# A change to a kernel

A Trainium2 kernel in raw Bass. Each change is traced through the code before it is run; then its result is given, and at the end why.

## The inputs

From the reference program:

~~~python
kernel_name = 'mk_adj_ffn_d2_adj_r2_1c24be'
~~~

The reference program's inputs, by name, type and shape:

~~~text
x: float32 [4096, 128]
adj: float32 [4096, 4096]
L0_gnn_W_in1: float32 [128, 256]
L0_gnn_b_in1: float32 [256]
L0_gnn_W_out1: float32 [256, 256]
L0_gnn_b_out1: float32 [256]
L0_gnn_W_self1: float32 [128, 256]
L0_gnn_b_self1: float32 [256]
L0_gnn_g1: float32 [256]
L0_gnn_be1: float32 [256]
L0_gnn_W_in2: float32 [256, 128]
L0_gnn_b_in2: float32 [128]
L0_gnn_W_out2: float32 [128, 128]
L0_gnn_b_out2: float32 [128]
L0_gnn_W_self2: float32 [256, 128]
L0_gnn_b_self2: float32 [128]
L0_gnn_g2: float32 [128]
L0_gnn_be2: float32 [128]
L0_ffn_gate_w: float32 [128, 8]
L0_ffn_gate_b: float32 [8]
L0_ffn_w1: float32 [8, 128, 512]
L0_ffn_b1: float32 [8, 512]
L0_ffn_w2: float32 [8, 512, 128]
L0_ffn_b2: float32 [8, 128]
L1_gnn_W: float32 [128]
L1_ffn_route_id: int32 [64]
L1_ffn_Wi: float32 [256, 128]
L1_ffn_bi: float32 [256]
L1_ffn_Wr: float32 [2, 16, 256, 256]
L1_ffn_br: float32 [2, 16, 256]
L1_ffn_Ws: float32 [2, 1, 256, 256]
L1_ffn_bs: float32 [2, 1, 256]
L1_ffn_Wo: float32 [128, 256]
L1_ffn_bo: float32 [128]
~~~

## The kernel

This version passes the check below. Parts that the changes do not touch are left out, as marked.

~~~python
from contextlib import ExitStack
import concourse.bass as bass
from concourse import mybir
F32 = mybir.dt.float32
BF16 = mybir.dt.bfloat16
I8 = mybir.dt.int8
I32 = mybir.dt.int32
U32 = mybir.dt.uint32
ALU = mybir.AluOpType
ACT = mybir.ActivationFunctionType
AX = mybir.AxisListType
ds = bass.ds
P = 128
N = 4096
D = 128
DH = 256
NT = N // P
BT = 4
BW = BT * P
NB = N // BW
HT = NT // 2
HALF = HT * BW
# ... lines 23 to 27 left out
CAP = -(-5 * N // (4 * E1))
# ... lines 29 to 39 left out
SEG = N // 64
SB = BW // SEG
KH = DH // P
L2 = 2
SH = SB // 2
NG = L2 * SB // SH
# ... lines 46 to 57 left out
CW = 2048
NC = HALF // CW
def build(nc, A, out):
    ctx = ExitStack()
    with ctx:
# ... lines 63 to 71 left out
        w_d = nc.dram_tensor("w_d", [L2 * E2, P, KH * DH], F32).ap()
        ring = [[sb(f"ring{s}{h}", [P, HALF]) for h in range(2)] for s in range(2)]
        S = sb("S", [P, NT * D])
        U = sb("U", [P, NT * D])
        R = sb("R", [P, NT * D])
        ident = sb("ident", [P, P])
# ... lines 78 to 84 left out
        w_s = W[:, 0:L2 * KH * DH]
# ... lines 86 to 115 left out
        at = 7 * BW + BT * ROW
# ... lines 117 to 130 left out
        at = 0
# ... lines 132 to 137 left out
        at = 7 * BW
# ... lines 139 to 145 left out
        e_y = [R[:, CAP * i:CAP * (i + 1)] for i in range(2)]
        e_lim, e_sub = [R[:, CAP * (2 + i):CAP * (3 + i)] for i in range(2)]
        e_odd = R[:, CAP * 4:CAP * 5].bitcast(I32)
        e_tags = [R[:, CAP * 5 + 2 * CT * i:CAP * 5 + 2 * CT * (i + 1)].rearrange("p (t c) -> p t c", t=CT, c=2) for i in range(2)]
# ... lines 150 to 156 left out
        b_r = part(at + KH, L2 * KH * E2)
        at += KH + L2 * KH * E2
        b_s = part(at, L2 * KH)
        w_g = part(at + L2 * KH, 1)
        at += L2 * KH + 1
        route_sb = part(at, N // SEG)[0:1].bitcast(I32)
        assert at + N // SEG <= WORK
        F2_INPUTS = [(w_i, "WiT"), (w_o, "WoT"), (b_o, "bo_bc"), (b_i, "bi"), (b_r, "br"), (b_s, "bs"),
                     (w_g, "gnn_W"), (route_sb[:, :], "route")]
        oT, x3_even, hn3, hT3, ob = [part(BW * i, BW) for i in range(5)]
        x3_odd = part(at + N // SEG, BW)
        assert at + N // SEG + BW <= WORK
        def x3_of(k):
            return (x3_even, x3_odd)[k % 2]
        h_b = part(5 * BW, KH * BW)
        h_a = U[:, 0:KH * BW]
        wst = [ring[0][1][:, KH * DH * i:KH * DH * (i + 1)] for i in range(L2 * SB)]
        SLICE = 4
        NS = L2 * E2 // SLICE
        def slice_of(i):
            l, c = i // (NS // L2), i % (NS // L2)
            return ring[0][l][:, c * SLICE * KH * DH:(c + 1) * SLICE * KH * DH].rearrange("p (e n) -> p e n", e=SLICE, n=KH * DH)
        STORED = ((), (), (0,), (1,), (2, 3), (4,), (5, 6), (7,))
        HC = D // 2
        NQ = NT // 2
        QP = NQ // 4
        SW = BW // 2
        tf = [ring[0][0][:, NQ * HC * i:NQ * HC * (i + 1)] for i in range(4)]
        T1, T2, T3, T4n = [v.rearrange("p (q c) -> p q c", q=NQ, c=HC) for v in tf]
        def form_buffer(v):
            return v.rearrange("p (q c) -> p q c", q=QP, c=SW)
        at = 4 * NQ * HC
        S1 = [form_buffer(ring[0][0][:, at + QP * SW * i:at + QP * SW * (i + 1)]) for i in range(2)]
        at += 2 * QP * SW
        S2 = [form_buffer(ring[0][0][:, at + QP * SW * i:at + QP * SW * (i + 1)]) for i in range(2)]
        at = KH * BW + 2 * BW
# ... lines 193 to 197 left out
        def parts(qq):
            v = ring[1][qq // 2][:, qq % 2 * QUART:(qq % 2 + 1) * QUART].rearrange("p (q j i c) -> p q j i c", q=QP, j=2, i=2, c=SW)
            return v[:, :, 0, 0, :], v[:, :, 1, 0, :], v[:, :, 0, 1, :], v[:, :, 1, 1, :]
        rows_of = S.rearrange("p (q j d c) -> p q j d c", q=NQ, j=2, d=2, c=HC)
        B11, B12, B21, B22 = rows_of[:, :, 0, 0, :], rows_of[:, :, 0, 1, :], rows_of[:, :, 1, 0, :], rows_of[:, :, 1, 1, :]
        SPLIT = range(1, NB)
        def quarters_done(b, qq):
            return 3 + (b - 1) * 4 + qq + 1
        def group_rows(g, m):
            at = m * BW + g * SH % SB * SEG
            return (h_b, h_a)[g * SH // SB][:, at:at + SH * SEG]
        HW = BW // 2
        H2 = BT // 2
        def turned(k, g, pair, m):
            if k == NB:
                return (T, PA)[g % 2][m][:, pair * P:(pair + 1) * P]
            return T[g % 2][:, (pair * KH + m) * P:(pair * KH + m + 1) * P]
        b_last = small[:, 48:48 + L2 * KH * SB].rearrange("p (lm s) -> p lm s", lm=L2 * KH, s=SB)
        raw = [U[:, KH * BW + BW * i:KH * BW + BW * (i + 1)] for i in range(2)]
        mv3 = e_rows[0][:, 0:2 * NT]
        rstd3, nm3, ve3 = [e_rows[0][:, NT * i:NT * (i + 1)] for i in range(2, 5)]
        def tiles(ap, n=BT, w=D):
            return ap.rearrange("p (t d) -> p t d", t=n, d=w)
        sel = R[:, BW:BW + 1]
        identb = R[:, BW + 4:BW + 4 + P // 2].bitcast(BF16)
        empties = R[:, BW + 128:BW + 128 + BW // 2].bitcast(BF16)
        fill = U[:, 0:10 * ROW]
        t_at = 1536
        t_in1T = R[:, t_at:t_at + 256]
        t_out1 = R[:, t_at + 256:t_at + 768]
        t_in2T = R[:, t_at + 768:t_at + 1024]
        t_out2 = R[:, t_at + 1024:t_at + 1152]
        t_bin2 = R[:, t_at + 1152:t_at + 1280]
        t_bs2 = R[:, t_at + 1280:t_at + 1408]
        t_s1 = R[:, t_at + 1408:t_at + 1664]
        t_bin1 = R[:, t_at + 1664:t_at + 1664 + KH]
        t_b1 = R[0:2, t_at - 256:t_at]
        t_in1d = R[:, t_at - 512:t_at - 256]
        minus = R[:, t_at - 640:t_at - 512]
        at_last = R[0:2, t_at - 768:t_at - 640]
        WEIGHTS = ((R[:, t_at:t_at + 1664 + KH], "first_weights"), (t_b1, "first_biases"), (b_us[:, D:2 * D], "b_out2_bc"),
# ... lines 239 to 246 left out
        PA = [pb(f"PA{i}", [P, BW]) for i in range(2)]
        SR = pb("SR", [P, BW])
        SM = pb("SM", [P, BW])
        T = [pb(f"T{i}", [P, BW]) for i in range(2)]
        O = [pb(f"O{i}", [P, BW]) for i in range(2)]
        HB = [PA[0], PA[1], SR, SM]
        LB = [SR, SM, O[0], O[1]]
        YB = [O[0], O[1], T[0]]
# ... lines 255 to 338 left out
        s_agg3 = sem("s_agg3")
# ... lines 340 to 345 left out
        s_oT = sem("s_oT")
        s_oTt = sem("s_oTt")
# ... lines 348 to 353 left out
        s_h0p = sem("s_h0p")
# ... lines 355 to 358 left out
        s_wg = [sem(f"s_wg{g}") for g in range(NG)]
        s_wu = sem("s_wu")
        s_l = sem("s_l")
# ... lines 362 to 369 left out
        s_out = sem("s_out")
        s_stored = sem("s_stored")
        s_fin2 = sem("s_fin2")
        def load_quarter(eng, M, b, slot, q):
            at = q % 2 * QUART
            eng.dma_start(ring[slot][q // 2][:, at:at + QUART],
                          M[ds(b, 1), :, q * QUART:(q + 1) * QUART].rearrange("o p n -> (o p) n")).then_inc(s_ring[slot][q], 16)
# ... lines 377 to 394 left out
        def store_half(eng, h):
            n = BT // 2
            at = (NB - 1) * BT + h * n
            eng.dma_start(out_t[:, at:at + n, :], tiles(ob[:, h * n * D:(h + 1) * n * D], n)).then_inc(s_last[h], 16)
        block = ctx.enter_context(nc.Block())
        @block.sync
        def _(sp):
            def load_x(c):
                lo, hi = XPARTS[c]
                sp.dma_start(S[:, lo * D:hi * D], A["x_cols"][:, lo * D:hi * D]).then_inc(s_xin[c], 16)
            def load_eighth(n):
                wide = QUART // 2
                done = s_ring[slot_of(0)][n // 2] if n % 2 else s_half[n // 2]
                sp.dma_start(ring[slot_of(0)][n // 4][:, n % 4 * wide:(n % 4 + 1) * wide],
                             adjc[ds(blk(0), 1), :, n * wide:(n + 1) * wide].rearrange("o p n -> (o p) n")).then_inc(done, 16)
# ... lines 410 to 441 left out
            def block_inputs(j, slot):
                sp.wait_ge(s_clean2, j - 1)
                alone(sp)
                sp.dma_start(thr2[slot][:, :], thr_d[ds(j, 1), :].to_broadcast([P, BW])).then_inc(s_thr2[slot], 16)
            def load_xb(j):
                sp.wait_ge(s_x1, j + 1)
                alone(sp)
                sp.dma_start(tiles(xb), x_t[:, ds(j * BT, BT), :]).then_inc(s_xb, 16)
# ... lines 450 to 479 left out
            def load_weights(e, par):
                sp.dma_start(e_w1[par], A["w1"][ds(e, 1)].rearrange("o p f -> (o p) f")).then_inc(s_ein[par], 16)
                sp.dma_start(e_w2[par], A["w2"][ds(e, 1)].rearrange("o p f -> (o p) f")).then_inc(s_ein[par], 16)
                sp.dma_start(e_b1[par], A["b1"][ds(e, 1)].rearrange("o p f -> (o p) f")).then_inc(s_ein[par], 16)
                sp.dma_start(e_b2[par], A["b2_bc"][ds(e, 1)].rearrange("o p f -> (o p) f")).then_inc(s_ein[par], 16)
# ... lines 485 to 487 left out
            for n, q in enumerate(ORDER2):
# ... lines 489 to 493 left out
                sp.dma_start(ring[0][q // 2][:, at:at + QUART], A["Wr"][q // 2, :, at:at + QUART]).then_inc(s_ring[0][q], 16)
            sp.wait_ge(s_sc, 16 * NT)
            def load_rows(e, par):
                sp.dma_start(tiles(e_rows[par], CT, ROW), disp_t[:, ds(e * CT, CT), :]).then_inc(s_rin[par], 16)
# ... lines 498 to 516 left out
            for c, (lo, hi) in enumerate(CHUNKS):
                sp.dma_start(tiles(R[:, lo * D:hi * D], hi - lo), y_t[:, lo:hi, :]).then_inc(s_yin[c], 16)
            def load_group(k, g):
                if k > 1:
                    sp.wait_ge(s_wu, (k - 2) * (L2 * SB) + (g + 1) * SH)
                    alone(sp)
                for n in range(g * SH, (g + 1) * SH):
                    l, s = n // SB, n % SB
                    e = sp.value_load(route_sb[0:1, ds((k - 1) * SB + s, 1)], min_val=0, max_val=E2 - 1)
                    sp.dma_start(wst[n], w_d[ds(e + l * E2, 1)].rearrange("o p n -> (o p) n")).then_inc(s_wg[g], 16)
            def refill3(b, q):
# ... lines 528 to 531 left out
                else:
                    sp.wait_ge(s_agg3, 1)
# ... lines 534 to 554 left out
            for g in range(NG):
                load_group(NB, g)
            sp.wait_ge(s_out, NB + 1)
# ... lines 558 to 563 left out
        def _(act):
            def check(k, q):
# ... lines 566 to 573 left out
                for col in range(q * NC // 2, (q + 1) * NC // 2):
                    src = ring[slot][col // NC][:, col % NC * CW:(col % NC + 1) * CW]
                    act.drain()
                    last = nc.scalar.activation(junk, src, ACT.Gelu, scale=GELU_SCALE, accum_out=csum[slot][:, col:col + 1])
                if q == 3:
                    last.then_inc(s_cnt, 1)
            def evac_hT(k):
                act.wait_ge(s_hTp, k + 1)
                nc.scalar.copy(hT[k % 2], T[0][:, :]).then_inc(s_hT, 1)
            def normalise(k):
                act.wait_ge(s_rstd, k + 1)
                alone(act)
                for t in range(BT):
                    zt = z1[:, t * DH:(t + 1) * DH]
                    last = nc.scalar.activation(zt, zt, ACT.Identity, bias=nm[:, t:t + 1], scale=rstd[:, t:t + 1])
                last.then_inc(s_z, 1)
            def relu_h1(k):
# ... lines 591 to 593 left out
                for f in range(KH):
                    last = nc.scalar.activation(h1T[:, f * BW:(f + 1) * BW], T[f][:, :], ACT.Relu,
                                                bias=gb1[:, KH + f:KH + f + 1], scale=gb1[:, f:f + 1])
# ... lines 597 to 611 left out
            def step2(k, slot, rnd, prev, nxt):
# ... lines 613 to 616 left out
                nc.scalar.copy(p2T, PA[1 - slot][:, :]).then_inc(s_p2, 1)
                act.wait_ge(s_hn2p, k)
                nc.scalar.copy(hnT, T[1][:, :]).then_inc(s_hn2T, 1)
                if k == NB:
                    act.wait_ge(s_shift, 1)
                    for t in range(BT):
                        at = (NB - 1) * BW + t * D
                        last = nc.scalar.activation(rows[:, t * ROW:t * ROW + D], S[:, at:at + D], ACT.Identity,
                                                    bias=placed[:, BT + t:BT + t + 1], scale=rstd[:, t:t + 1])
# ... lines 626 to 629 left out
            def expert(e, par):
                act.wait_ge(s_xTp, e + 1)
                nc.scalar.copy(e_xT[:, 0:BW], T[0][:, :])
                nc.scalar.copy(e_xT[:, BW:CAP], T[1][:, 0:CAP - BW]).then_inc(s_xT, 1)
# ... lines 634 to 651 left out
            for c, (lo, hi) in enumerate(CHUNKS):
                if c >= FIRST:
                    act.wait_ge(s_rstd3, c + 1)
                    alone(act)
                    for t in range(lo, hi):
                        last = nc.scalar.activation(S[:, t * D:(t + 1) * D], R[:, t * D:(t + 1) * D], ACT.Identity,
                                                    bias=nm3[:, t:t + 1], scale=rstd3[:, t:t + 1])
                    last.then_inc(s_hid2, 1)
            def last_inputs():
                for h in range(2):
                    act.wait_ge(s_hn3p, NB + h)
                    nc.scalar.copy(hT3[:, h * HW:(h + 1) * HW], T[h][:, h * HW:(h + 1) * HW]).then_inc(s_hT3, 1)
                for h in range(2):
                    act.wait_ge(s_h0p, NB + h)
                    for m in range(KH):
                        last = nc.scalar.activation(h_a[:, m * BW + h * HW:m * BW + (h + 1) * HW], O[h][:, m * HW:(m + 1) * HW],
                                                    ACT.Relu, bias=b_i[:, m:m + 1])
                    last.then_inc(s_h0, 1)
                for g in range(NG):
                    act.wait_ge(s_la, g + 1)
# ... lines 672 to 677 stand in the diff
                        e = act.value_load(route_sb[0:1, ds((NB - 1) * SB + s, 1)], min_val=0, max_val=E2 - 1)
                        last = nc.scalar.copy(b_last[:, :, s:s + 1], b_r.rearrange("p (lm e) -> p lm e", lm=L2 * KH, e=E2)[:, :, ds(e, 1)])
                    last.then_inc(s_bl, 1)
                    return
# ... lines 682 to 690 stand in the diff
                for m in range(KH):
                    last = nc.scalar.activation(h_a[:, m * BW:(m + 1) * BW], O[m][:, :], ACT.Relu, bias=b_i[:, m:m + 1])
                last.then_inc(s_h0, 1)
                for n in range(L2 * SB):
                    l, s = n // SB, n % SB
                    dst = (h_b, h_a)[l]
# ... lines 697 to 702 stand in the diff
                        alone(act)
                    for m in range(KH):
                        src = turned(k, n // SH, s % SH // 2, m)[:, s % 2 * SEG:(s % 2 + 1) * SEG]
                        last = nc.scalar.activation(dst[:, m * BW + s * SEG:m * BW + (s + 1) * SEG], src, ACT.Relu,
                                                    bias=b_r[:, ds(e + (l * KH + m) * E2, 1)])
                    if s % SH == SH - 1:
                        last.then_inc(s_l, 1)
            peeled(act, step3, lambda k: step3(k, 0, 0, True, False))
            act.wait_ge(s_out, NB + 2)
            alone(act)
            store_half(act, 1)
        @block.gpsimd
        def _(pool):
            nc.gpsimd.memset(ident[:, :], 0.0)
# ... lines 717 to 720 left out
            nc.gpsimd.affine_select(out=ident[:, :], in_=ident[:, :], compare_op=ALU.not_equal, fill=1.0, base=0,
# ... lines 722 to 725 left out
            def inv_sqrt(n, var, s_in, at_in, s_out, nth, ve=ve, rstd=rstd):
# ... lines 727 to 731 left out
                nc.gpsimd.tensor_tensor(rstd[:, 0:n], ve[:, 0:n], neg_half[:, 0:1].to_broadcast([P, n]), ALU.pow).then_inc(s_out, 1)
# ... lines 733 to 739 left out
            nc.gpsimd.affine_select(out=minus, in_=ident[:, :], compare_op=ALU.not_equal, fill=-1.0, base=-LAST,
                                    pattern=[[0, P]], channel_multiplier=1)
            pool.drain()
            nc.gpsimd.tensor_copy(identb, ident[:, :])
# ... lines 744 to 758 left out
            def own_T2(k):
# ... lines 760 to 764 left out
                nc.gpsimd.tensor_tensor(R[:, at], R[:, at], own, ALU.add).then_inc(s_own, 1)
# ... lines 766 to 811 left out
            def store_rows(k):
                pool.wait_ge(s_out, k + 1)
                alone(pool)
                nc.gpsimd.dma_start(out_t[:, ds((k - 1) * BT, BT), :], tiles(ob)).then_inc(s_stored, 16)
            def add_bias(k, normed):
                pool.wait_ge(s_hn3, normed)
                alone(pool)
                nc.gpsimd.tensor_tensor(tiles(x3_of(k)), tiles(x3_of(k)), b_o.unsqueeze(1).to_broadcast([P, BT, D]), ALU.add).then_inc(s_x3b, 1)
# ... lines 820 to 831 left out
        def _(dve):
# ... lines 833 to 846 left out
            def normalise_x(c):
                dve.wait_ge(s_rstd0, c + 1)
                alone(dve)
                for t in range(*XPARTS[c]):
                    tile = S[:, t * D:t * D + LAST]
                    last = nc.vector.tensor_scalar(tile, tile, mv0[:, 2 * t:2 * t + 1], rstd0[:, t:t + 1], ALU.subtract, ALU.mult)
                last.then_inc(s_hn, 1)
            def moments_x(c):
# ... lines 855 to 857 left out
                for t in range(lo, hi):
                    nc.vector.bn_stats(st0[:, 6 * t:6 * t + 6], S[:, t * D:(t + 1) * D])
# ... lines 860 to 863 left out
                nc.vector.memset(tiles(S[:, lo * D:hi * D], hi - lo)[:, :, LAST:D], 1.0)
# ... lines 865 to 869 left out
            def mask_block(slot, th, tmp):
                for h in range(2):
                    with dve.Fori(0, HT) as t:
                        piece = ring[slot][h][:, ds(t * BW, BW)]
# ... lines 874 to 893 left out
            def row_of_sums(src):
                nc.vector.transpose(fix_turn, src)
# ... lines 896 to 910 left out
            def masked_products(k):
# ... lines 912 to 918 left out
                with dve.Fori(0, D) as d:
                    nc.vector.memset(fix_acc, 0.0)
                    dve.drain()
                    for h in range(2):
                        with dve.Fori(0, HT) as t:
                            nc.vector.scalar_tensor_tensor(fix_acc, ring[slot_of(k)][h][:, ds(t * BW, BW)],
                                                           S[:, ds(t * D + d + h * HT * D, 1)], fix_acc, ALU.mult, ALU.add)
                            dve.drain()
                    row_of_sums(fix_acc)
                    nc.vector.scalar_tensor_tensor(aT, fix_acc, ident[:, ds(d, 1)], aT, ALU.mult, ALU.add)
                    dve.drain()
                nc.vector.tensor_scalar(SR[:, :], fix_acc, 0.0, None, ALU.is_le)
# ... lines 931 to 965 left out
            def self_rows(k):
                for u in range(2):
# ... lines 968 to 970 left out
                    nc.vector.tensor_copy(z1[:, some], O[u][:, :]).then_inc(s_zpre, 1)
# ... lines 972 to 985 left out
            def layer2_inputs(k):
                dve.drain()
                for u in range(2):
                    dve.wait_ge(s_u2, k * 2 + u + 1)
                    alone(dve)
                    src = O[u].rearrange("p (t c) -> p t c", t=2, c=2 * D)
# ... lines 992 to 998 left out
            def aggregate(k):
                dve.wait_ge(s_agg, k + 1)
                alone(dve)
                nc.vector.tensor_copy(aT, PA[k % 2][:, :]).then_inc(s_raw, 1)
# ... lines 1003 to 1008 left out
            def fold_weights():
# ... lines 1010 to 1021 left out
                nc.vector.tensor_copy(b_us[:, 0:D], O[1][:, 2 * D:3 * D]).then_inc(s_wready, 1)
# ... lines 1023 to 1067 left out
            def add_branch(k):
# ... lines 1069 to 1073 left out
                for t in range(BT):
                    c = slice(t * D, (t + 1) * D)
                    last = nc.vector.scalar_tensor_tensor(o2[:, c], T[0][:, c], rb4[:, t:t + 1], R[:, ds(j * BW + t * D, D)], ALU.mult, ALU.add)
# ... lines 1077 to 1089 left out
                x1 = S[:, ds(j * BW, BW)]
                nc.vector.scalar_tensor_tensor(x1, o2, 0.0, xb, ALU.max, ALU.add).then_inc(s_x1, 1)
                dve.drain()
            def route(k):
# ... lines 1094 to 1097 left out
                x1 = [S[:, ds(j * BW + t * D, D)] for t in range(BT)]
# ... lines 1099 to 1114 left out
                nc.vector.tensor_tensor(e3(lg), e3(SR[:, 0:BT * E1]), bce(rstd[:, 0:BT]), ALU.mult)
# ... lines 1116 to 1159 left out
            nc.vector.tensor_copy(gsum, SR[:, BT * E1:(BT + 1) * E1])
# ... lines 1161 to 1167 left out
            def self_weights():
                dve.wait_ge(s_wself, 16)
                alone(dve)
                for l in range(L2):
                    for kk in range(KH):
                        diag = w_s[:, (l * KH + kk) * DH + kk * P:(l * KH + kk) * DH + (kk + 1) * P]
                        nc.vector.tensor_tensor(diag, diag, ident[:, :], ALU.add)
# ... lines 1175 to 1183 left out
            nc.vector.memset(small[:, 8:12], 0.0).then_inc(s_out, 1)
            nc.vector.memset(small[:, 12:16], 0.0).then_inc(s_ye, 1)
            nc.vector.memset(small[:, 16:20], 0.0).then_inc(s_oT, 2)
            nc.vector.memset(small[:, 20:24], 0.0).then_inc(s_oTt, 1)
# ... lines 1188 to 1192 left out
            def expert(e, par, rnd):
# ... lines 1194 to 1199 left out
                def scale(n):
# ... lines 1201 to 1220 left out
                if e == E1 - 2:
                    read(0)
                    dve.drain()
                    scale(0)
# ... lines 1225 to 1227 left out
                    scale(1)
                    finite(1)
                elif e < E1 - 1:
                    read(0)
                    dve.drain()
                    scale(0)
                    read(1).then_inc(s_ye, 1)
                    finite(0)
                    scale(1)
                    finite(1)
                else:
                    for n in range(len(LPARTS)):
                        read(n)
                        dve.drain()
                        scale(n)
                        finite(n)
            def add_self(i):
                l = i // (NS // L2)
# ... lines 1246 to 1261 left out
            for l in range(L2):
# ... lines 1263 to 1266 left out
            def add_y(c):
                cols = slice(CHUNKS[c][0] * D, CHUNKS[c][1] * D)
                dve.wait_ge(s_yin[c], 16)
                nc.vector.tensor_tensor(R[:, cols], R[:, cols], S[:, cols], ALU.add)
            def moments_y(c):
# ... lines 1272 to 1274 left out
                for t in range(lo, hi):
                    nc.vector.bn_stats(st6[:, 6 * (t - lo):6 * (t - lo) + 6], R[:, t * D:(t + 1) * D])
# ... lines 1277 to 1286 left out
            for c in range(1, len(CHUNKS)):
                moments_y(c)
                if c == FIRST:
                    for first in range(FIRST):
                        dve.wait_ge(s_rstd3, first + 1)
                        alone(dve)
                        for t in range(*CHUNKS[first]):
                            tc = slice(t * D, (t + 1) * D)
                            last = nc.vector.tensor_scalar(S[:, tc], R[:, tc], mv3[:, 2 * t:2 * t + 1], rstd3[:, t:t + 1], ALU.subtract, ALU.mult)
                        last.then_inc(s_hid, 1)
            def raw_rows(k, g):
                dve.wait_ge(s_wu, (k - 1) * (L2 * SB) + (g + 1) * SH)
                alone(dve)
                if g >= 2:
                    dve.wait_ge(s_rt, (k - 1) * NG + g - 1)
                    alone(dve)
                nc.vector.tensor_copy(raw[g % 2], LB[g][:, :]).then_inc(s_rc, 1)
            def relu_rows(k, g):
                l, s = g * SH // SB, g * SH % SB
                dve.wait_ge(s_rt, (k - 1) * NG + g + 1)
                alone(dve)
                for m in range(KH):
                    src = (T, PA)[g % 2][m][:, 0:SH * SEG]
                    bias = b_last[:, l * KH + m, s:s + SH].unsqueeze(2).to_broadcast([P, SH, SEG])
                    add = nc.vector.tensor_tensor(tiles(group_rows(g, m), SH, SEG), tiles(src, SH, SEG), bias, ALU.add)
                    if m == 0:
                        add.then_inc(s_la, 1)
                dve.drain()
                rows = group_rows(g, KH - 1)
                nc.vector.tensor_scalar(rows, rows, 0.0, None, ALU.max).then_inc(s_lv, 1)
            def last_hn3():
                x3 = x3_of(NB)
                dve.wait_ge(s_agg3, NB)
                alone(dve)
                for h in range(2):
                    at = slice(h * HW, (h + 1) * HW)
                    nc.vector.tensor_scalar(oT[:, at], PA[1][:, at], w_g[:, 0:1], None, ALU.mult).then_inc(s_oT, 1)
                for h in range(2):
# ... lines 1325 to 1334 stand in the diff
                    for t in range(h * H2, (h + 1) * H2):
# ... lines 1336 to 1341 stand in the diff
                    for g in (2 * l, 2 * l + 1):
                        raw_rows(NB, g)
                    for g in (2 * l, 2 * l + 1):
                        relu_rows(NB, g)
            def row_forms():
                nc.vector.tensor_tensor(sel_all[:, 0:HC], ident[:, 0:HC], ident[:, HC:P], ALU.add)
                nc.vector.tensor_tensor(sel_all[:, HC:P], ident[:, 0:HC], ident[:, HC:P], ALU.add)
                nc.vector.tensor_copy(sel_low[:, 0:HC], ident[:, 0:HC])
                nc.vector.tensor_tensor(sel_low[:, HC:P], ident[:, 0:HC], ident[:, HC:P], ALU.add)
                dve.wait_ge(s_wkept, 16 * NS)
                alone(dve)
                dve.wait_ge(s_hid2, len(CHUNKS) - FIRST)
# ... lines 1354 to 1382 left out
            def add_cross(b):
                dve.wait_ge(s_e, b)
                alone(dve)
                nc.vector.tensor_tensor(Fh, PA[0][:, SW:BW], Eh, ALU.add).then_inc(s_f, 1)
                dve.drain()
            def add_outer(b):
                dve.wait_ge(s_quart3, quarters_done(b, 3))
                alone(dve)
                nc.vector.tensor_tensor(Eh[HC:P, :], PA[1][HC:P, SW:BW], Eh[HC:P, :], ALU.add).then_inc(s_ef, 1)
            def aggregate_rows(k):
                x3 = x3_of(k)
                dve.wait_ge(s_oTt, k + 1)
                alone(dve)
                nc.vector.tensor_tensor(x3, T[0][:, :], R[:, ds((k - 1) * BW, BW)], ALU.add).then_inc(s_x3, 1)
                dve.drain()
                stats(lambda t: x3[:, t * D:(t + 1) * D], BT).then_inc(s_mv4, 1)
            def normed(k):
                x3 = x3_of(k)
                dve.wait_ge(s_rstd4, k)
                alone(dve)
                for t in range(BT):
                    c = slice(t * D, (t + 1) * D)
                    last = nc.vector.tensor_scalar(hn3[:, c], x3[:, c], mv8[:, t, 0:1], rstd[:, t:t + 1], ALU.subtract, ALU.mult)
                last.then_inc(s_hn3, 1)
            def out_rows3(k):
                dve.wait_ge(s_x3b, k)
                alone(dve)
                if k > 1:
                    dve.wait_ge(s_stored, (k - 1) * 16)
# ... lines 1412 to 1418 stand in the diff
                    add_outer(k - 1)
                sum_forms(k, 1)
                cross_forms(k, 1)
                second_forms(k, 1)
                third_forms(k, 1)
                aggregate_rows(k)
                if k > 1:
                    out_rows3(k - 1)
                normed(k)
                sum_forms(k, 2)
                cross_forms(k, 2)
                second_forms(k, 2)
# ... lines 1431 to 1460 left out
            for h in range(2):
# ... lines 1462 to 1464 left out
                nc.vector.tensor_tensor(ob[:, at], T[h][:, at], x3_of(NB)[:, at], ALU.add).then_inc(s_out, 1)
            dve.drain()
        @block.tensor
        def _(pe):
            def weight_products():
                pe.wait_ge(s_wprep, 1)
                pe.wait_ge(s_const, 2)
                nc.tensor.matmul(SR[:, 0:DH], minus, t_s1, start=True, stop=False)
                nc.tensor.matmul(SR[:, 0:DH], at_last, t_b1, start=False, stop=True)
                for kk in range(KH):
                    nc.tensor.matmul(O[0][:, 0:DH], t_in1d[:, kk * P:(kk + 1) * P], t_out1[:, kk * DH:(kk + 1) * DH], start=kk == 0, stop=kk == KH - 1)
                for kk in range(KH):
                    nc.tensor.matmul(O[1][:, kk * D:(kk + 1) * D], t_in2T[:, kk * P:(kk + 1) * P], t_out2, start=True, stop=True)
                nc.tensor.matmul(O[1][:, 2 * D:3 * D], t_bin2, t_out2, start=True, stop=True).then_inc(s_wprod, 1)
            def keep_warm(n, moving, bank):
                for _ in range(n):
                    nc.tensor.matmul(bank[:, :], ident[:, :], moving, start=True, stop=True)
# ... lines 1482 to 1486 left out
            def empty_cols(k):
                pe.wait_ge(s_diag, k + 1)
                nc.tensor.matmul(SR[:, :], onesb[:, :], empties, start=True, stop=True).then_inc(s_erow, 1)
# ... lines 1490 to 1492 left out
            def products(X, slot, lo, hi, s_quarter, order=range(NT), bank=None):
                out_T = PA[slot if bank is None else bank]
                for n in range(lo, hi):
                    t = order[n]
                    mm = nc.tensor.matmul(out_T[:, :], X[:, t * D:(t + 1) * D], ring[slot][t // HT][:, (t % HT) * BW:(t % HT + 1) * BW],
                                          start=n == 0, stop=n == NT - 1)
                    if n % QT == QT - 1 and n < NT - 1:
                        mm.then_inc(s_quarter, 1)
                return mm
            def products1(k, lo, hi):
                slot = slot_of(k)
                for t in range(lo, hi):
# ... lines 1505 to 1514 left out
                    mm = nc.tensor.matmul(PA[k % 2][:, :], S[:, t * D:(t + 1) * D], ring[slot][t // HT][:, (t % HT) * BW:(t % HT + 1) * BW],
                                          start=t == 0, stop=t == NT - 1)
                return mm
            def self_rows(k):
                pe.wait_ge(s_wready, 1)
                pe.wait_ge(s_hT, k + 1)
                for t in range(BT):
                    if k > 0 and t % 2 == 0:
                        pe.wait_ge(s_u2u, (k - 1) * 2 + t // 2 + 1)
                    mm = nc.tensor.matmul(O[t // 2][:, t % 2 * DH:(t % 2 + 1) * DH], hT[k % 2][:, t * P:(t + 1) * P], W_s1, start=True, stop=True)
                    if t % 2 == 1:
                        mm.then_inc(s_self, 1)
            def out_rows(k):
                pe.wait_ge(s_aT, k + 1)
                for t in range(BT):
                    if t % 2 == 0:
                        pe.wait_ge(s_zpre, k * 2 + t // 2 + 1)
                    nc.tensor.matmul(O[t // 2][:, t % 2 * DH:(t % 2 + 1) * DH], aT[:, t * P:(t + 1) * P], W_io, start=True, stop=True).then_inc(s_o1, 1)
            def turn_h(k):
# ... lines 1534 to 1537 left out
                for t in range(BT):
                    at = blk(k) * BW + t * P
                    last = nc.tensor.transpose(T[0][:, t * P:(t + 1) * P], S[:, at:at + P], ident[:, :])
                last.then_inc(s_hTp, 1)
            def turn_z(k):
                pe.wait_ge(s_z, k + 1)
                pe.wait_ge(s_hT, min(k + 2, NB))
                for f in range(KH):
                    for t in range(BT):
                        last = nc.tensor.transpose(T[f][:, t * P:(t + 1) * P], z1[:, t * DH + f * P:t * DH + (f + 1) * P], ident[:, :])
                last.then_inc(s_zT, 1)
            def layer2_products(k):
                pe.wait_ge(s_h1T, k + 1)
                for t in range(BT):
                    if t % 2 == 0:
                        pe.wait_ge(s_o1u, k * BT + t + 2)
                    o = O[t // 2][:, (t % 2) * 2 * D:(t % 2 + 1) * 2 * D]
                    for f in range(KH):
                        mm = nc.tensor.matmul(o, h1T[:, f * BW + t * P:f * BW + (t + 1) * P], W_us[:, f, :], start=f == 0, stop=f == KH - 1)
                    if t % 2 == 1:
                        mm.then_inc(s_u2, 1)
# ... lines 1559 to 1570 left out
            for _ in range(WARM):
                nc.tensor.matmul(PA[1][:, 0:P], ident[:, :], ident[:, :], start=True, stop=True)
# ... lines 1573 to 1575 left out
            def tail_a(k):
                pe.wait_ge(s_p2, k + 2)
                pe.wait_ge(s_t2u, k)
                for t in range(BT):
                    last = nc.tensor.transpose(T[0][:, t * P:(t + 1) * P], p2T[:, t * P:(t + 1) * P], ident[:, :])
                last.then_inc(s_t2, 1)
            def tail_b(k):
                pe.wait_ge(s_x1, k + 1)
                for t in range(BT):
                    at = (k - 1) * BW + t * P
                    last = nc.tensor.transpose(T[1][:, t * P:(t + 1) * P], S[:, at:at + P], ident[:, :])
                last.then_inc(s_hn2p, 1)
            def tail_c(k):
                pe.wait_ge(s_hn2T, k)
                for t in range(BT):
                    last = nc.tensor.matmul(SR[:, t * E1:(t + 1) * E1], hnT[:, t * P:(t + 1) * P], wgate[:, :], start=True, stop=True)
# ... lines 1592 to 1598 left out
            def step2(k, slot, rnd, prev, nxt):
                sl = 1 - slot
                if not prev:
# ... lines 1602 to 1612 left out
                    nc.tensor.matmul(SR[:, BT * E1:(BT + 1) * E1], ones[:, :], wgate[:, :], start=True, stop=True).then_inc(s_gsum, 1)
# ... lines 1614 to 1630 left out
            def last2(k):
                tail_a(k)
                keep_warm(6, S[:, 0:BW], PA[0])
                tail_b(k)
                tail_c(k)
                keep_warm(1, S[:, 0:BW], PA[0])
                tail_d(k)
            peeled(pe, step2, last2)
            def turn_rows(par, rnd):
                pe.wait_ge(s_rin[par], rnd * 16 + 16)
                xr = e_rows[par]
                for q in range(CT):
                    bank, c = (T[0], q) if q < BT else (T[1], 0)
                    last = nc.tensor.transpose(bank[:, c * P:(c + 1) * P], xr[:, q * ROW:q * ROW + D], ident[:, :])
                last.then_inc(s_xTp, 1)
            def expert(e, par, rnd, more):
# ... lines 1647 to 1660 left out
                for bank, (lo, hi) in zip(O, EPARTS):
                    for q in range(lo, hi):
                        c = q - lo
                        for f in range(FK):
                            mm = nc.tensor.matmul(bank[:, c * D:(c + 1) * D], e_hm[:, f * CAP + q * P:f * CAP + (q + 1) * P],
                                                  e_w2[par][:, f * D:(f + 1) * D], start=f == 0, stop=f == FK - 1)
                    mm.then_inc(s_yp, 1)
            def last_expert(e, par):
# ... lines 1669 to 1675 left out
                def second(n):
# ... lines 1677 to 1680 left out
                    for q in range(lo, hi):
                        c = q - lo
                        for f in range(FK):
                            mm = nc.tensor.matmul(YB[n][:, c * D:(c + 1) * D], e_hm[:, f * CAP + q * P:f * CAP + (q + 1) * P],
                                                  e_w2[par][:, f * D:(f + 1) * D], start=f == 0, stop=f == FK - 1)
                    mm.then_inc(s_yp, 1)
# ... lines 1687 to 1693 left out
                keep_warm(10, ring[1][0][:, 0:BW], PA[0])
            keep_warm(12, S[:, 0:BW], PA[0])
# ... lines 1696 to 1699 left out
            keep_warm(2, ring[1][0][:, 0:BW], PA[0])
            def products3(k, bank, lo, hi):
                for t in range(lo, hi):
# ... lines 1703 to 1710 left out
                    mm = nc.tensor.matmul(PA[bank][:, :], S[:, t * D:(t + 1) * D], ring[1][t // HT][:, (t % HT) * BW:(t % HT + 1) * BW],
                                          start=t == 0, stop=t == NT - 1)
                    if t % QT == QT - 1 and t < NT - 1:
                        mm.then_inc(s_quart3, 1)
                return mm
            def pair(bank, cols, low, low_in, high, high_in, start=False):
                nc.tensor.matmul(bank[0:HC, cols], low, low_in, start=start, stop=False, skip_group_check=True)
                return nc.tensor.matmul(bank[HC:P, cols], high, high_in, start=start, stop=False, skip_group_check=True)
            def first_pairs(k, qq, lo=0, hi=QP):
# ... lines 1720 to 1722 left out
                for q in range(lo, hi):
                    pair(PA[0], slice(0, SW), B11[:, qq * QP + q, :], q11[:, q, :], T2[:, qq * QP + q, :], S2[c % 2][:, q, :],
                         start=qq == 0 and q == 0)
            def cross_pairs(k, qq):
# ... lines 1727 to 1729 left out
                for q in range(0, QP, 2):
                    mm = pair(PA[0], slice(SW, BW), T3[:, qq * QP + q, :], s3[:, q, :], T3[:, qq * QP + q + 1, :], s3[:, q + 1, :])
                if qq == 3:
                    mm.then_inc(s_cross, 1)
            def right_pairs(k, qq, lo=0, hi=QP):
                c = (k - 1) * 4 + qq
                q22 = parts(qq)[3]
                if qq == 0:
                    pe.wait_ge(s_oT, k + 2)
                pe.wait_ge(s_form, 4 * c + 1)
                for q in range(lo, hi):
                    pair(PA[1], slice(SW, BW), T4n[:, qq * QP + q, :], q22[:, q, :], T1[:, qq * QP + q, :], S1[c % 2][:, q, :],
                         start=qq == 0 and q == 0)
            def left_pairs(k, qq, lo=0, hi=QP):
                c = (k - 1) * 4 + qq
                q12 = parts(qq)[1]
                pe.wait_ge(s_form, 4 * c + 4)
                for q in range(lo, hi):
                    mm = pair(PA[1], slice(0, SW), B21[:, qq * QP + q, :], q12[:, q, :], B22[:, qq * QP + q, :], S4[c % 2][:, q, :])
                if hi == QP:
                    mm.then_inc(s_quart3, 1)
            def select(b):
                pe.wait_ge(s_ef, b)
                for h in range(2):
                    some = slice(h * HC, (h + 1) * HC)
                    nc.tensor.matmul(PA[1][some, SW:BW], sel_all[:, some], Fh, start=False, stop=True, skip_group_check=True)
                for h in range(2):
                    some = slice(h * HC, (h + 1) * HC)
                    mm = nc.tensor.matmul(PA[1][some, 0:SW], sel_low[:, some], Eh, start=False, stop=True, skip_group_check=True)
# ... lines 1759 to 1770 stand in the diff
            def h0_half(h):
                pe.wait_ge(s_hT3, NB + h)
                for m in range(KH):
                    last = nc.tensor.matmul(O[h][:, m * HW:(m + 1) * HW], w_i[:, m * P:(m + 1) * P], hT3[:, h * HW:(h + 1) * HW], start=True, stop=True)
                last.then_inc(s_h0p, 1)
            def turn_sum(k):
                pe.wait_ge(s_oT, k + 2)
                if k > 1:
                    pe.wait_ge(s_l, (k - 1) * NG - 1)
                for t in range(BT):
                    last = nc.tensor.transpose(T[0][:, t * P:(t + 1) * P], oT[:, t * P:(t + 1) * P], ident[:, :])
                last.then_inc(s_oTt, 1)
            def turn_hn3(k):
                pe.wait_ge(s_hn3, k)
                for t in range(BT):
                    last = nc.tensor.transpose(T[1][:, t * P:(t + 1) * P], hn3[:, t * P:(t + 1) * P], ident[:, :])
                last.then_inc(s_hn3p, 1)
            def h0(k):
                pe.wait_ge(s_hT3, k)
                for m in range(KH):
                    for h in range(2):
                        at = m * P + h * HC
                        last = nc.tensor.matmul(O[m][h * HC:(h + 1) * HC, :], w_i[:, at:at + HC], hT3, start=True, stop=True)
                last.then_inc(s_h0p, 1)
            def routed(k, g):
                l, half = g * SH // SB, g % (SB // SH)
# ... lines 1797 to 1803 stand in the diff
                    pe.wait_ge(s_l, (k - 1) * NG + g - SB // SH + 1)
                    if k == NB:
                        pe.wait_ge(s_lv, g - SB // SH + 1)
                pe.wait_ge(s_wg[g], 16 * SH * k)
                for pair in range(SH // 2):
                    s0 = half * SH + 2 * pair
                    n0 = l * SB + s0
                    for kk in range(KH):
                        for c in range(2):
                            s = s0 + c
                            mm = nc.tensor.matmul(LB[g][c * SEG:(c + 1) * SEG, pair * DH:(pair + 1) * DH],
                                                  src[:, kk * BW + s * SEG:kk * BW + (s + 1) * SEG],
                                                  wst[n0 + c][:, kk * DH:(kk + 1) * DH], start=kk == 0, stop=kk == KH - 1)
                            if kk == KH - 1:
                                mm.then_inc(s_wu, 1)
            def turn_routed(k, g):
                pe.wait_ge(s_rc, (k - 1) * NG + g + 1)
                for c in range(SH // 2 * KH):
                    last = nc.tensor.transpose(turned(k, g, c // KH, c % KH), raw[g % 2][:, c * P:(c + 1) * P], ident[:, :])
                last.then_inc(s_rt, 1)
            def out_proj(k):
                if k < NB:
                    pe.wait_ge(s_l, k * NG)
                for t in range(BT):
                    if k == NB and t % 2 == 0:
                        pe.wait_ge(s_l, (k - 1) * NG + 3 + t // 2)
                        pe.wait_ge(s_lv, 3 + t // 2)
# ... lines 1831 to 1837 stand in the diff
            def layer(k, l):
                routed(k, 2 * l)
                routed(k, 2 * l + 1)
            def split_block(k):
                pe.wait_ge(s_tform, 1)
                if k > 1:
                    pe.wait_ge(s_f, k - 1)
                first_pairs(k, 0)
                if k > 1:
                    select(k - 1)
                cross_pairs(k, 0)
                right_pairs(k, 0)
                turn_sum(k)
                if k > 1:
                    out_proj(k - 1)
                left_pairs(k, 0)
# ... lines 1854 to 1856 left out
                cross_pairs(k, 1)
                left_pairs(k, 1, 0, 2)
                h0(k)
                left_pairs(k, 1, 2)
                right_pairs(k, 2)
                layer(k, 0)
                first_pairs(k, 2)
                turn_routed(k, 0)
                turn_routed(k, 1)
                cross_pairs(k, 2)
                left_pairs(k, 2)
                first_pairs(k, 3)
# ... lines 1869 to 1888 stand in the diff
                layer(k, 1)
                turn_routed(k, 2)
                turn_routed(k, 3)
                out_proj(k)
            pe.wait_ge(s_oT, 1)
            products3(0, 1, 0, NT).then_inc(s_agg3, 1)
            for k in SPLIT:
                split_block(k)
            last3(NB)
def kernel(**inputs):
    import numpy as _np
    import concourse.bacc as _bacc
# ... lines 1901 to 1909 left out
    def rep(v):
        return _np.broadcast_to(v.reshape(-1, P).T[:, :, None], (P, v.size // P, P)).reshape(P, -1)
    L = {
        "x": g["x"],
        "adj_cols": cols(g["adj"]),
        "adjT_cols": cols(g["adj"].T),
        "x_cols": g["x"].reshape(NT, P, D).transpose(1, 0, 2).reshape(P, NT * D),
        "first_weights": _np.concatenate([
            by_part(_np.ascontiguousarray(g["L0_gnn_W_in1"].T)).reshape(P, -1), by_part(g["L0_gnn_W_out1"]).reshape(P, -1),
            g["L0_gnn_W_in2"].T, g["L0_gnn_W_out2"], rep(g["L0_gnn_b_in2"]), bc(g["L0_gnn_b_self2"]), g["L0_gnn_W_self1"],
            g["L0_gnn_b_in1"].reshape(KH, P).T], axis=1),
# ... lines 1921 to 1923 left out
        "gb1": _np.concatenate([g["L0_gnn_g1"].reshape(KH, P).T, g["L0_gnn_be1"].reshape(KH, P).T], axis=1),
# ... lines 1925 to 1934 left out
        "WiT": g["L1_ffn_Wi"].T,
        "bi": g["L1_ffn_bi"].reshape(KH, P).T,
        "Wr": g["L1_ffn_Wr"].reshape(L2, E2, DH, KH, P).transpose(0, 4, 1, 3, 2).reshape(L2, P, E2 * KH * DH),
        "br": g["L1_ffn_br"].reshape(L2, E2, KH, P).transpose(3, 0, 2, 1).reshape(P, L2 * KH * E2),
        "WsT": g["L1_ffn_Ws"].reshape(L2, DH, KH, P).transpose(3, 0, 2, 1).reshape(P, L2 * KH * DH),
        "bs": g["L1_ffn_bs"].reshape(L2, KH, P).transpose(2, 0, 1).reshape(P, L2 * KH),
        "WoT": by_part(_np.ascontiguousarray(g["L1_ffn_Wo"].T)).reshape(P, -1),
# ... lines 1942 to 1953 left out
~~~

## The check

Each version is built for the chip and then run in the instruction-level simulator with its race detector on. The run must end, and the outputs must be finite and agree with the reference within bounds. A version can fail by a data race, a semaphore race, a deadlock, NaN or inf, wrong values, a read of memory that it has not written, or a refusal by the build. The simulator fills memory that was never written with NaN and refuses most reads of bytes that still belong to an earlier tile.

## Change 1, to the kernel above

~~~diff
--- before.py
+++ after.py
@@ -672,6 +672,10 @@
                     alone(act)
                     rows = group_rows(g, 0)
                     nc.scalar.activation(rows, rows, ACT.Relu).then_inc(s_l, 1)
+            def scaled_sum(k):
+                act.wait_ge(s_agg3, k)
+                act.wait_ge(s_oTt, k)
+                nc.scalar.activation(oT, PA[1][:, :], ACT.Copy, scale=w_g[:, 0:1]).then_inc(s_oT, 1)
             def step3(k, slot, rnd, prev, nxt):
                 if not prev:
                     for s in range(SB):
@@ -682,9 +686,8 @@
                 if k == NB:
                     last_inputs()
                     return
-                act.wait_ge(s_agg3, k)
-                act.wait_ge(s_oTt, k)
-                nc.scalar.activation(oT, PA[1][:, :], ACT.Copy, scale=w_g[:, 0:1]).then_inc(s_oT, 1)
+                if k == 1:
+                    scaled_sum(1)
                 act.wait_ge(s_hn3p, k)
                 nc.scalar.copy(hT3, T[1][:, :]).then_inc(s_hT3, 1)
                 act.wait_ge(s_h0p, k)
@@ -697,6 +700,8 @@
                     if n == SB and k in SPLIT:
                         act.wait_ge(s_cross, k)
                         nc.scalar.copy(Eh, PA[0][:, 0:SW]).then_inc(s_e, 1)
+                    if n == L2 * SB - SH // 2 and k + 1 < NB:
+                        scaled_sum(k + 1)
                     e = act.value_load(route_sb[0:1, ds((k - 1) * SB + s, 1)], min_val=0, max_val=E2 - 1)
                     if s % SH == 0:
                         act.wait_ge(s_rt, (k - 1) * NG + n // SH + 1)
@@ -1325,10 +1330,9 @@
                     at = slice(h * HW, (h + 1) * HW)
                     dve.wait_ge(s_oTt, NB + 1 + h)
                     alone(dve)
-                    nc.vector.tensor_tensor(x3[:, at], T[h][:, at], R[:, ds((NB - 1) * BW + h * HW, HW)], ALU.add)
+                    nc.vector.tensor_tensor(x3[:, at], O[h][:, at], R[:, ds((NB - 1) * BW + h * HW, HW)], ALU.add)
                     dve.drain()
                     stats(lambda t: x3[:, t * D:(t + 1) * D], (h + 1) * H2, h * H2).then_inc(s_mv4, 1)
-                out_rows3(NB - 1)
                 for h in range(2):
                     dve.wait_ge(s_rstd4, NB + h)
                     alone(dve)
@@ -1336,6 +1340,7 @@
                         c = slice(t * D, (t + 1) * D)
                         last = nc.vector.tensor_scalar(hn3[:, c], x3[:, c], mv8[:, t, 0:1], rstd[:, t:t + 1], ALU.subtract, ALU.mult)
                     last.then_inc(s_hn3, 1)
+                out_rows3(NB - 1)
                 dve.wait_ge(s_bl, 1)
                 alone(dve)
                 for l in range(L2):
@@ -1412,7 +1417,7 @@
                     alone(dve)
                 dve.wait_ge(s_fin, k)
                 alone(dve)
-                nc.vector.tensor_tensor(ob, SR[:, :], x3_of(k), ALU.add).then_inc(s_out, 1)
+                nc.vector.tensor_tensor(ob, (PA[0] if k == NB - 1 else SR)[:, :], x3_of(k), ALU.add).then_inc(s_out, 1)
                 dve.drain()
             def split_step(k):
                 if k > 1:
@@ -1759,12 +1764,12 @@
                 mm.then_inc(s_agg3, 1)
             def turn_sum_half(h):
                 pe.wait_ge(s_oT, NB + 2 + h)
-                pe.wait_ge(s_l, (NB - 1) * NG - 1 + h)
                 for t in range(h * H2, (h + 1) * H2):
-                    last = nc.tensor.transpose(T[h][:, t * P:(t + 1) * P], oT[:, t * P:(t + 1) * P], ident[:, :])
+                    last = nc.tensor.transpose(O[h][:, t * P:(t + 1) * P], oT[:, t * P:(t + 1) * P], ident[:, :])
                 last.then_inc(s_oTt, 1)
             def turn_hn3_half(h):
                 pe.wait_ge(s_hn3, NB + h)
+                pe.wait_ge(s_l, (NB - 1) * NG - 1 + h)
                 for t in range(h * H2, (h + 1) * H2):
                     last = nc.tensor.transpose(T[h][:, t * P:(t + 1) * P], hn3[:, t * P:(t + 1) * P], ident[:, :])
                 last.then_inc(s_hn3p, 1)
@@ -1797,7 +1802,7 @@
                 src = (h_a, h_b)[l]
                 if g == 0:
                     pe.wait_ge(s_h0, k)
-                    pe.wait_ge(s_out, k)
+                    pe.wait_ge(s_out, min(k, NB - 1))
                 elif g == 1 and k == NB:
                     pe.wait_ge(s_h0, NB + 1)
                 if l == 1:
@@ -1831,7 +1836,7 @@
                     for kk in range(KH):
                         for h in range(2):
                             at = kk * BW + t * P + h * HC
-                            mm = nc.tensor.matmul((T[t // 2] if k == NB else SR)[h * HC:(h + 1) * HC, t * D:(t + 1) * D], h_a[:, at:at + HC],
+                            mm = nc.tensor.matmul((T[t // 2] if k == NB else PA[0] if k == NB - 1 else SR)[h * HC:(h + 1) * HC, t * D:(t + 1) * D], h_a[:, at:at + HC],
                                                   w_o[:, kk * D:(kk + 1) * D], start=kk == 0, stop=kk == KH - 1)
                     if t == BT - 1 or k == NB and t == 1:
                         mm.then_inc(s_fin, 1)
@@ -1869,20 +1874,23 @@
                 cross_pairs(k, 3)
                 layer(k, 1)
                 right_pairs(k, 3)
+                if k == NB - 1:
+                    left_pairs(k, 3)
                 turn_routed(k, 2)
                 turn_routed(k, 3)
-                left_pairs(k, 3)
+                if k < NB - 1:
+                    left_pairs(k, 3)
             def last3(k):
                 select(NB - 1)
                 turn_sum_half(0)
                 turn_sum_half(1)
-                out_proj(NB - 1)
-                keep_warm(1, S[:, 0:BW], PA[0])
+                keep_warm(3, S[:, 0:BW], PA[1])
                 turn_hn3_half(0)
-                keep_warm(1, S[:, 0:BW], PA[0])
+                keep_warm(1, S[:, 0:BW], PA[1])
                 turn_hn3_half(1)
                 h0_half(0)
                 h0_half(1)
+                out_proj(NB - 1)
                 layer(k, 0)
                 turn_routed(k, 0)
                 turn_routed(k, 1)
~~~

### Trace

1. Hunks in the diff's order.
- ACT: new `scaled_sum(k)`, holding the old scaling of PA[1] into `oT` (waits `s_agg3`, `s_oTt`; increments `s_oT`).
- ACT `step3`: the inline scaling is kept only for k = 1.
- ACT loop: at n == 14 with k + 1 < NB, `scaled_sum(k + 1)` is issued.
- DVE `last_hn3`: x3 is formed from O[h], not T[h]. `out_rows3(NB - 1)` moves below the two hn3 halves.
- DVE `out_rows3`: block 7 reads PA[0], not SR.
- PE `turn_sum_half`: writes O[h] and loses the `s_l` wait. `turn_hn3_half` gains that wait.
- PE `routed`: the `s_out` wait is capped at NB - 1 = 7.
- PE `out_proj(7)`: writes PA[0].
- PE block 7: `left_pairs(7, 3)` moves ahead of the two `turn_routed` calls.
- PE `last3`: warm-up goes to PA[1], and `out_proj(NB - 1)` moves behind both `h0_half` calls.

Constants: NB = 8, KH = 2, BW = 512, SB = 8, SH = 4, NG = 4, HW = 256.

2. `scaled_sum` counts. `s_oT` starts at 2 by the memset, and `scaled_sum(1)` brings it to 3, which `turn_sum(1)` awaits (`k + 2`). In `step3(1)` at n = 14, `scaled_sum(2)` needs `s_agg3 >= 2`, which `select(1)` gives in `split_block(2)`, and `s_oTt >= 2`, which `turn_sum(1)` gives. The last early call is in `step3(6)`, for block 7, ending at 9. `step3(7)` issues none, and DVE adds 10 and 11. No call is lost or doubled.

3. Does the early call deadlock? ACT at n = 14 has published `s_l` for groups 0 to 2 only. Before `select(k)`, the printed PE lines wait on `s_tform`, `s_f` and `s_ef`. `s_e` was raised at n = 8, ahead of the call. `turn_sum(k + 1)` wants `s_l >= k * NG - 1`, three groups of block k, already given at n = 11. It writes T[0], while the remaining two activations read T[1] through `turned(k, 3, ...)`. `out_proj(k)`, which wants all four groups, stands after `select(k)`. The waits inside `first_pairs` are left out. On the printed lines there is no cycle.

4. Are PA[1] and `oT` safe? `right_pairs(k + 1, 0)` has `pe.wait_ge(s_oT, k + 2)` with its own k, so PA[1] is rewritten only after the scaling. `oT` is overwritten only after `s_oTt` says the preceding transposes are done. The ACT operands are those of the old instruction, so legality is unchanged.

5. O[h] as target of `turn_sum_half`. Its last users are groups 2 and 3 of block 7, with LB[2] = O[0] and LB[3] = O[1], copied by DVE with `s_rc`. PE passed `turn_routed(7, 3)`, waiting `s_rc >= 28`, before `last3`. The next writer, `h0_half(0)`, waits `s_hT3 >= 8`, which descends from hn3, which DVE issues after both x3 reads. Both sides are closed.

6. T[h] in `turn_hn3_half`: the moved wait gives `s_l >= 27` and 28, covering ACT's reads of T[0] by group 2 and of T[1] by group 3. The removed wait therefore follows its bank.

7. SR and `s_out`. `s_out` begins at 1, and `out_rows3(1)` to `out_rows3(6)` bring it to 7. Since block 7 no longer uses SR, `routed(8, 0)` at 7 covers the last SR read. PA[0] for block 7 is next written by `turn_routed(8, 1)`, which waits for `s_rc` from `raw_rows`, placed after `out_rows3(7)` on DVE. That protects the read of PA[0].

8. Warm-up on PA[1]: `turn_sum_half(1)` waits `s_oT >= 11`, after both DVE reads of PA[1], and the warm-up follows on PE. `left_pairs(7, 3)` earlier only needs `s_form`. The order of those forms on DVE is partly left out, but the raw copies' `s_wu` and `s_rt` waits are already satisfiable, so no printed line makes a cycle.

9. `out_proj(7)` after `h0_half`. What does it read? `h_a[:, at:at + HC]`, block 7's second-layer output, because ACT writes `dst = (h_b, h_a)[l]` with l = 1. Its wait is `s_l >= 28`, so producer to reader is ordered. Who overwrites `h_a` next? In `last_inputs`, ACT runs `act.wait_ge(s_h0p, NB + h)` and then writes `h_a[:, m * BW + h * HW : ...]` with Relu of O[h].

10. By hand: `h0(1)` to `h0(7)` leave `s_h0p` at 7. PE's `h0_half(0)` makes it 8, and ACT may then write `h_a` columns 0:256 and 512:768. PE still has `h0_half(1)` to run, and only then does `out_proj(7)` begin reading columns 0:512 and 512:1024. After `h0_half(1)`, at 9, ACT may write 256:512 and 768:1024 while `out_proj(7)` reads the same bytes.

11. Does another wait close it? ACT's earlier waits in `last_inputs` are `s_hn3p` 8 and 9, both raised by PE before `out_proj(7)`. There is no wait on `s_fin`, `s_out` or any later PE increment ahead of the Relu. PE waits for nothing from ACT that would hold the write back. In the older order `out_proj(7)` preceded `h0_half` on PE; the Trainium skill states that matmuls start and complete in program order, so `s_h0p` then implied its reads were over. That implication is gone, and engines are otherwise ordered only by semaphores. The write-after-read on `h_a` is unordered.

12. Does deadlock come first? `out_rows3(7)` waits `s_fin >= 7`; PE reaches `out_proj(7)` with `s_l` 28 and `s_hT3` 8 and 9 satisfied from hn3, now issued before `out_rows3(7)`. No stall appears.

13. Forecast: the bank moves and counts hold, but the `h_a` overlap between ACT's first-stage Relu of block 8 and PE's `out_proj(7)` lacks any order on every schedule. The race detector should report it. Corrupted rows 3072 to 3583 would be the consequence if the values were compared instead.

Verdict before the run: it fails with a data race (chance of passing: 4 in 100).

### Result

The version failed with a data race.

~~~text
RaceCondition: Single-core race (core 0)
WRITE(U) without proper synchronization with prior op READ(U) which is PE instruction #2616, but this WRITE is only synchronized with PE instructions through #2613.
Prior Instruction I-14225 :  PE Matmult wait:S[s_l]>=28 out=[dt.float32@PA0_set:[[512, 64], [1, 128]]] in=[dt.float32@work_set+3988:[[5696, 128], [1, 128]], dt.float32@U_set:[[4096, 128], [1, 64]]] start_tensor_calc=True stop_tensor_calc=False tile_size=(128, 64) tile_position=(0, 0) 
Current Instruction I-5870 : ACT Activation wait:S[s_h0p]>=8 out=[dt.float32@U_set:[[4096, 128], [1, 256]]] in=[dt.float32@O0_set:[[512, 128], [1, 256]], dt.float32@work_set+4372:[[5696, 128], [1, 1]], 1, 0] func=ActivationFunctionType.Relu 
~~~

## Trying a fix

Step 11 found it: READ(U) is PE #2616, the first `out_proj(7)` matmul (`s_l >= 28`); the WRITE is ACT's Relu under `s_h0p >= 8`, covering PE through #2613. The moved `out_proj(NB - 1)` must again precede `h0_half(0)`; `split_block` already keeps that order.

~~~diff
--- before.py
+++ after.py
@@ -1889,7 +1889,7 @@
                 keep_warm(1, S[:, 0:BW], PA[1])
                 turn_hn3_half(1)
+                out_proj(NB - 1)
                 h0_half(0)
                 h0_half(1)
-                out_proj(NB - 1)
                 layer(k, 0)
                 turn_routed(k, 0)
~~~

Both `s_h0p` 8 and 9 now come from matmuls behind all of `out_proj(7)`, so ACT's writes to `h_a` follow its reads. The projection still stands behind both `turn_hn3_half` calls and still uses PA[0]. Its `s_l >= 28` is already met there, so no wait cycle arises and no count changes. The remaining risk is a second fault hidden behind this race, in later uses of PA[0] or in left-out Pool and DVE lines. Chance of passing: 88 in 100.

The patched version passed the check.

The pass confirms that moving the call removes the reported race, and that no second fault in the left-out lines stops this check; the patched version was not run on a chip. It cures the fault. It takes back one part of the change: `out_proj(NB - 1)` no longer follows `h0_half`, whose matmuls queue behind it, though it stays behind `turn_hn3_half`. An `s_fin >= 7` wait in `last_inputs` before the Relu is another place, untested.

## Why change 1 failed

The deciding rule is that a semaphore wait speaks only for what is ordered before the increments that it needs: where the increment sits on a compute instruction, as here, earlier compute work of the raising engine, and what that engine had itself waited for. The Trainium skill calls unsynced concurrent access between engines a real hazard, so results on a chip could be wrong too; the failing version was not run there. Before the change `out_proj(NB - 1)` stood ahead of both `turn_hn3_half` and `h0_half` on PE, so `s_hn3p` and `s_h0p` both implied that its reads of `h_a` were over. DVE's `out_rows3(NB - 1)`, with its `s_fin` wait ahead of the hn3 halves, led to the same order. The change moved both calls, and none of these orders was left.

The trace in hindsight. Steps 9 to 11 decided it and hold. Step 3's "remaining two activations" is wrong: n = 14 and 15 with KH = 2 make four. Step 7's "block 7 no longer uses SR" and "covers the last SR read" are wrong: `routed(7, 0)` writes LB[0] = SR, and its read by `raw_rows` is covered by `turn_routed(7, 0)` waiting `s_rc >= 25`, not by `s_out >= 7`. Step 3's list of PE waits before `select(k)` also leaves out the printed `s_form` wait of `left_pairs(k, 3)`, which for k below 7 stands between `turn_routed(k, 3)` and the next block. None of these affects the finding. Steps 3 and 8 leaned on left-out lines; the patched version's pass shows no deadlock from the early `scaled_sum` or the moved `left_pairs`, since both remain in it.

To carry over. When an instruction group is moved later on its engine past one that increments a semaphore, list the buffers the moved group reads or writes. Then check every access on another engine that relied on that increment to mean the group was done, and look for another path of waits that still orders it.
